# A change to a kernel

A Trainium2 kernel in Tile. Each change is traced through the code before it is run; then its result is given, and at the end why.

## The inputs

The reference program's inputs, by name, type and shape:

~~~text
x: float32 [8, 64, 64, 192]
L0_conv_W_in: float32 [768, 192]
L0_conv_conv_w: float32 [384, 1, 3, 3]
L0_conv_conv_b: float32 [384]
L0_conv_x_proj_weight: float32 [2, 70, 384]
L0_conv_A_logs: float32 [12]
L0_conv_Ds: float32 [12]
L0_conv_dt_bias: float32 [12]
L0_conv_init_states: float32 [12, 64, 32]
L0_conv_W_out: float32 [192, 384]
L0_conv_W1: float32 [768, 192]
L0_conv_b1: float32 [768]
L0_conv_W2: float32 [192, 768]
L0_conv_b2: float32 [192]
L1_conv_bn1_g: float32 [96]
L1_conv_bn1_b: float32 [96]
L1_conv_bn1_m: float32 [96]
L1_conv_bn1_v: float32 [96]
L1_conv_bn2_g: float32 [96]
L1_conv_bn2_b: float32 [96]
L1_conv_bn2_m: float32 [96]
L1_conv_bn2_v: float32 [96]
L1_conv_bn3_g: float32 [96]
L1_conv_bn3_b: float32 [96]
L1_conv_bn3_m: float32 [96]
L1_conv_bn3_v: float32 [96]
L1_conv_conv1_w: float32 [3, 3, 96, 96]
L1_conv_conv1_b: float32 [96]
L1_conv_conv2_w: float32 [3, 3, 96, 96]
L1_conv_conv2_b: float32 [96]
L1_conv_conv3_w: float32 [1, 1, 96, 96]
L1_conv_conv3_b: float32 [96]
L1_conv_ln_g: float32 [96]
L1_conv_ln_b: float32 [96]
L1_conv_in_proj_w: float32 [384, 96]
L1_conv_conv2d_w: float32 [3, 3, 1, 192]
L1_conv_conv2d_b: float32 [192]
L1_conv_x_proj_w: float32 [4, 38, 192]
L1_conv_dt_proj_w: float32 [4, 192, 6]
L1_conv_dt_proj_b: float32 [4, 192]
L1_conv_A_logs: float32 [4, 192, 16]
L1_conv_Ds: float32 [4, 192]
L1_conv_out_norm_g: float32 [192]
L1_conv_out_norm_b: float32 [192]
L1_conv_out_proj_w: float32 [96, 192]
~~~

## The kernel

This version passes the check below. Parts that the changes do not touch are left out, as marked.

~~~python
from contextlib import ExitStack
import concourse.bass as bass
import concourse.tile as tile
from concourse import mybir
from concourse.bass import ds
from concourse.masks import make_identity, make_upper_triangular
from concourse._compat import with_exitstack
F32 = mybir.dt.float32
BF16 = mybir.dt.bfloat16
AF = mybir.ActivationFunctionType
ALU = mybir.AluOpType
PSUM = bass.MemoryType.PSUM
DRAM = bass.MemoryType.DRAM
HH = WW = 64
L = HH * WW
PW = WW + 2
C = 192
CH = C // 2
NB = L // 512
RB = 512 // WW
TAPS = [(dy, dx) for dy in range(3) for dx in range(3)]
INNER0 = 384
NJ = INNER0 // 128
NH, HP, N0 = 6, 64, 32
# ... lines 25 to 30 stand in the diff
UD = 128 // NS
UN = 128 // UD
NXP = 4 * NS + 2 * RK
def reversed_free(ap):
    part, (step, n) = ap.ap
    return bass.AP(ap.tensor, ap.offset + (n - 1) * step, [list(part), [-step, n]])
def wh(ap):
    return ap.rearrange("p (h w) -> p w h", h=HH)
def wh_to_hw(ap):
    return ap.rearrange("p (w h) -> p h w", w=WW)
def bcast(ap, axis, n):
    ap = ap.unsqueeze(axis)
    shape = list(ap.shape)
    shape[axis] = n
    return ap.to_broadcast(shape)
def clear_border(nc, pad):
    nc.gpsimd.memset(pad[:, 0, :], 0.0)
    nc.gpsimd.memset(pad[:, PW - 1, :], 0.0)
    nc.gpsimd.memset(pad[:, 1 : PW - 1, 0:1], 0.0)
    nc.gpsimd.memset(pad[:, 1 : PW - 1, PW - 1 : PW], 0.0)
def softplus(nc, out, x, a, b):
    nc.vector.scalar_tensor_tensor(a, x, -1.0, x, ALU.mult, ALU.min)
    nc.scalar.activation(a, a, AF.Exp)
    nc.vector.tensor_scalar_add(b, a, 1.0)
    nc.vector.scalar_tensor_tensor(a, b, 1.0, a, ALU.subtract, ALU.subtract)
    nc.scalar.activation(b, b, AF.Ln)
    nc.vector.tensor_sub(b, b, a)
    nc.vector.scalar_tensor_tensor(out, x, 0.0, b, ALU.max, ALU.add)
def diagonals(nc, out, ident, w):
    for t in range(len(TAPS)):
        nc.vector.tensor_scalar_mul(out[:, t, :], ident, w[:, t : t + 1])
def layer0(tc, B, x, p, x1d):
# ... lines 63 to 89 stand in the diff
        make_upper_triangular(nc, tri, val=1.0, diag=True)
        after = cp.tile([128, 128], F32, tag="after", name="after")
        nc.gpsimd.memset(after, 1.0)
        nc.vector.tensor_sub(after, after, tri)
        ones = cp.tile([128, N0], F32, tag="ones", name="ones")
        nc.gpsimd.memset(ones, 1.0)
# ... lines 96 to 322 stand in the diff
        cp = top.enter_context(tc.tile_pool(name="c1", bufs=1))
        dp = top.enter_context(tc.tile_pool(name="d1", bufs=1, space=DRAM))
        def const(src, shape, tag):
            t = cp.tile(shape, F32, tag=tag, name=tag)
            nc.sync.dma_start(out=t, in_=src)
            return t
        k = {}
        for n in ("conv1_w", "conv2_w"):
            k[n] = p[n]
        k["conv3_w"] = const(p["conv3_w"], [CH, CH], "conv3_w")
        k["conv3_b"] = const(p["conv3_b"].unsqueeze(1), [CH, 1], "conv3_b")
        k["in_proj"] = const(p["in_proj"], [CH, 2 * DI], "in_proj")
        k["out_a"] = const(p["out_proj"][0:128], [128, CH], "out_a")
        k["out_b"] = const(p["out_proj"][128:DI], [DI - 128, CH], "out_b")
        k["xp"] = const(p["xp"].rearrange("g t p m -> p g t m"), [128, 2, 3, NXP], "xp")
        k["dtw"] = cp.tile([NXP, 2, 3, 128], F32, tag="dtw", name="dtw")
        nc.sync.dma_start(out=k["dtw"][4 * NS : NXP], in_=p["dtw"].rearrange("g r t m -> r g t m"))
        k["dtb"] = const(p["dtb"].rearrange("g t p -> p g t"), [128, 2, 3], "dtb")
        ds2 = const(p["ds"].rearrange("g t p -> p g t"), [128, 2, 3], "ds2")
        neg_a = const(p["a_logs"].rearrange("g t p u -> p g t u"), [128, 2, 3, UN], "neg_a")
        nc.scalar.activation(neg_a, neg_a, AF.Exp)
        nc.vector.tensor_scalar_mul(neg_a, neg_a, -1.0)
        k["neg_a"] = neg_a
        k["dsum"] = cp.tile([128, 3], F32, tag="dsum", name="dsum")
        nc.vector.tensor_add(k["dsum"], ds2[:, 0, :], ds2[:, 1, :])
        nc.vector.tensor_add(k["dsum"][:, 0:1], k["dsum"][:, 0:1], k["dsum"][:, 1:2])
        for n in ("ln_g", "ln_b"):
            k[n] = const(p[n].unsqueeze(1), [CH, 1], n)
        for n, rows in (("a", slice(0, 128)), ("b", slice(128, DI))):
            size = rows.stop - rows.start
            for v in ("out_norm_g", "out_norm_b"):
                k[v + n] = const(p[v][rows].unsqueeze(1), [size, 1], v + n)
        k["eps"] = cp.tile([128, 1], F32, tag="eps", name="eps")
        nc.gpsimd.memset(k["eps"], 1e-5)
        k["one"] = cp.tile([128, 1], F32, tag="one", name="one")
        nc.gpsimd.memset(k["one"], 1.0)
        k["minus"] = cp.tile([128, 1], F32, tag="minus", name="minus")
        nc.gpsimd.memset(k["minus"], -1.0)
        for i, bias in (("1", None), ("2", "conv1_b"), ("3", "conv2_b")):
            g, b, m, v = (const(p[f"bn{i}_{n}"].unsqueeze(1), [CH, 1], f"bn{i}_{n}") for n in "gbmv")
            nc.scalar.activation(v, v, AF.Sqrt, bias=k["eps"][:CH])
            nc.vector.reciprocal(v, v)
            nc.vector.tensor_mul(g, g, v)
            if bias is None:
                nc.vector.tensor_scalar_mul(m, m, -1.0)
            else:
                cb = const(p[bias].unsqueeze(1), [CH, 1], bias)
                nc.vector.tensor_sub(m, cb, m)
            nc.vector.tensor_mul(m, m, g)
            nc.vector.tensor_add(b, b, m)
            k["s" + i], k["t" + i] = g, b
        ident = cp.tile([128, 128], F32, tag="ident", name="ident")
        make_identity(nc, ident)
        k["ident"] = ident
        for n, size in (("m96", CH), ("m192", DI)):
            k[n] = cp.tile([128, 128], F32, tag=n, name=n)
            nc.gpsimd.memset(k[n], 1.0 / size)
        k["spread"] = cp.tile([96, 4, 128], BF16, tag="spread", name="spread")
        fold = cp.tile([128, 32], F32, tag="fold", name="fold")
        nc.vector.tensor_copy(fold, ident[:, 0:32])
        for r in range(1, 4):
            nc.vector.tensor_add(fold, fold, ident[:, 32 * r : 32 * (r + 1)])
        for j in range(4):
            nc.vector.tensor_copy(
                k["spread"][:, j, :].rearrange("p (n c) -> p n c", c=UD), bcast(fold[:96, UD * j : UD * (j + 1)], 1, NS)
            )
        col = cp.tile([128, UD], F32, tag="col", name="col")
        nc.vector.tensor_copy(col, ident[:, 0:UD])
        for n in range(1, NS):
            nc.vector.tensor_add(col, col, ident[:, UD * n : UD * (n + 1)])
        k["gather"] = cp.tile([128, 4, 32], F32, tag="gather", name="gather")
        nc.gpsimd.memset(k["gather"], 0.0)
        for j in range(4):
            nc.vector.tensor_copy(k["gather"][:, j, UD * j : UD * (j + 1)], col)
        k["dba"] = const(p["dw_b"][0:128].unsqueeze(1), [128, 1], "dba")
        k["dbb"] = cp.tile([128, 1], F32, tag="dbb", name="dbb")
        for half in range(2):
            nc.sync.dma_start(out=k["dbb"][half * 64 : (half + 1) * 64], in_=p["dw_b"][128:DI].unsqueeze(1))
        k["diag_a"] = dp.tile([128, 9, 128], F32, tag="diag_a", name="diag_a")
        k["diag_b"] = dp.tile([64, 9, 128], F32, tag="diag_b", name="diag_b")
        with tc.tile_pool(name="dw1", bufs=1) as tp:
# ... lines 404 to 407 left out
            da = tp.tile([128, 9, 128], F32, tag="da", name="da")
            diagonals(nc, da, ident, dwa)
            nc.sync.dma_start(out=k["diag_a"], in_=da)
            db = tp.tile([64, 9, 128], F32, tag="db", name="db")
            for half in range(2):
                diagonals(nc, db[:, :, half * 64 : (half + 1) * 64], ident[:64, :64], dwb)
            nc.sync.dma_start(out=k["diag_b"], in_=db)
        k["xn"] = dp.tile([CH, L], F32, tag="xn", name="xn")
        with tc.For_i(0, B, 1) as b:
            image1(tc, x1d[ds(b, 1)].rearrange("o c l -> (o c) l"), out[ds(b, 1)].rearrange("o g c l -> (o g) c l"), k)
def image1(tc, x1, out, k):
    nc = tc.nc
    short = x1.rearrange("(i g) l -> g i l", g=2)
    conv_branch(tc, x1[0:CH], short[0], out[0], k)
    with tc.tile_pool(name="u1", bufs=1) as up, tc.tile_pool(name="y1", bufs=1) as yp:
        u = [up.tile([128, L], F32, tag=f"u{t}", name=f"u{t}") for t in range(3)]
        scan_inputs(tc, x1[CH:C], u, k)
        y = [yp.tile([128, L], F32, tag=f"y{t}", name=f"y{t}") for t in range(2)]
        nc.scalar.activation(y[0], u[0], AF.Copy, scale=k["dsum"][:, 0:1])
        nc.scalar.activation(y[1], u[2], AF.Copy, scale=k["dsum"][:, 2:3])
        selective_scan(tc, u, y, k)
        scan_outputs(tc, y, short[1], out[1], k)
def conv_branch(tc, xl, short, out, k):
    nc = tc.nc
    def conv(ps, pad, w, r):
        for t, (dy, dx) in enumerate(TAPS):
            nc.tensor.matmul(
                ps.rearrange("p (h w) -> p h w", w=WW), lhsT=w[:, t, :],
                rhs=pad[:, r * RB + dy : (r + 1) * RB + dy, dx : dx + WW], start=t == 0, stop=t == 8,
            )
    def inner(pad, r, n=RB):
        return pad[:, 1 + r * RB : 1 + r * RB + n, 1 : 1 + WW]
    with (
        tc.tile_pool(name="pad1", bufs=1) as padp,
        tc.tile_pool(name="a1", bufs=3) as ap,
        tc.tile_pool(name="ps1a", bufs=2, space=PSUM) as pp,
    ):
        w1 = padp.tile([CH, 9, CH], F32, tag="w1", name="w1")
        nc.sync.dma_start(out=w1, in_=k["conv1_w"])
        w2 = padp.tile([CH, 9, CH], F32, tag="w2", name="w2")
        nc.sync.dma_start(out=w2, in_=k["conv2_w"])
        pa = padp.tile([CH, PW, PW], F32, tag="pa", name="pa")
        pb = padp.tile([CH, PW, PW], F32, tag="pb", name="pb")
        clear_border(nc, pa)
        clear_border(nc, pb)
        for q in range(4):
            xt = ap.tile([CH, L // 4], F32, tag="xt", name="xt")
            nc.sync.dma_start(out=xt, in_=xl[:, q * L // 4 : (q + 1) * L // 4])
            nc.scalar.activation(
                inner(pa, 2 * q, 2 * RB), xt.rearrange("p (h w) -> p h w", w=WW), AF.Identity, scale=k["s1"], bias=k["t1"]
            )
        for r in range(NB):
            ps = pp.tile([CH, 512], F32, tag="c1", name="ps_c1")
            conv(ps, pa, w1, r)
            nc.scalar.activation(
                inner(pb, r), ps.rearrange("p (h w) -> p h w", w=WW), AF.Relu, scale=k["s2"], bias=k["t2"]
            )
        for r in range(NB):
            cols = slice(r * 512, (r + 1) * 512)
            sh = ap.tile([CH, 512], F32, tag="sh", name="sh")
            nc.sync.dma_start(out=sh, in_=short[:, cols])
            ps = pp.tile([CH, 512], F32, tag="c2", name="ps_c2")
            conv(ps, pb, w2, r)
            y = ap.tile([CH, 512], F32, tag="y", name="y")
            nc.scalar.activation(y, ps, AF.Relu, scale=k["s3"], bias=k["t3"])
            ps = pp.tile([CH, 512], F32, tag="c3", name="ps_c3")
            nc.tensor.matmul(ps, lhsT=k["conv3_w"], rhs=y, start=True, stop=True)
            o = ap.tile([CH, 512], F32, tag="o", name="o")
            nc.scalar.activation(o, ps, AF.Relu, bias=k["conv3_b"])
            nc.vector.tensor_add(o, o, sh)
            nc.sync.dma_start(out=out[:, cols], in_=o)
def scan_inputs(tc, xr, u, k):
    nc = tc.nc
    with (
        tc.tile_pool(name="pad2", bufs=1) as padp,
        tc.tile_pool(name="b1", bufs=2) as bp,
        tc.tile_pool(name="ps1b", bufs=2, space=PSUM) as pp,
    ):
        pa = padp.tile([128, PW, PW], F32, tag="pa", name="pa")
        pb = padp.tile([DI - 128, PW, PW], F32, tag="pb", name="pb")
        diag_a = padp.tile([128, 9, 128], F32, tag="diag_a", name="diag_a")
        nc.sync.dma_start(out=diag_a, in_=k["diag_a"])
        diag_b = padp.tile([64, 9, 128], F32, tag="diag_b", name="diag_b")
        nc.sync.dma_start(out=diag_b, in_=k["diag_b"])
        clear_border(nc, pa)
        clear_border(nc, pb)
        for r in range(NB):
            cols = slice(r * 512, (r + 1) * 512)
            xt = bp.tile([CH, 512], F32, tag="xt", name="xt", bufs=3)
            nc.sync.dma_start(out=xt, in_=xr[:, cols])
            xn = normalized(nc, bp, pp, [xt], [k["m96"][:CH, :CH]], k)[0]
            nc.vector.tensor_scalar(xn, xn, k["ln_g"], k["ln_b"], ALU.mult, ALU.add)
            nc.scalar.dma_start(out=k["xn"][:, cols], in_=xn)
            for pad, c0, c1 in ((pa, 0, 128), (pb, 128, DI)):
                ps = pp.tile([128, 512], F32, tag="in", name="ps_in")
                nc.tensor.matmul(ps[: c1 - c0], lhsT=k["in_proj"][:, c0:c1], rhs=xn, start=True, stop=True)
                nc.vector.tensor_copy(
                    pad[:, 1 + r * RB : 1 + (r + 1) * RB, 1 : 1 + WW],
                    ps[: c1 - c0].rearrange("p (h w) -> p h w", w=WW),
                )
        for r in range(NB):
            cols, rows = slice(r * 512, (r + 1) * 512), slice(r * RB, (r + 1) * RB)
            for pad, diag in ((pa, diag_a), (pb, diag_b)):
                ps = pp.tile([128, 512], F32, tag="cv", name="ps_cv")
                psv = ps.rearrange("p (h w) -> p h w", w=WW)
                for t, (dy, dx) in enumerate(TAPS):
                    nc.tensor.matmul(
                        psv, lhsT=diag[:, t, :], rhs=pad[:, r * RB + dy : (r + 1) * RB + dy, dx : dx + WW],
                        start=t == 0, stop=t == 8,
                    )
                if pad is pa:
                    nc.scalar.activation(u[0][:, cols], ps, AF.Silu, bias=k["dba"])
                    nc.scalar.activation(wh_to_hw(u[1])[:, rows, :], psv, AF.Silu, bias=k["dba"])
                else:
                    lo, hi = slice(0, 64), slice(64, 128)
                    nc.scalar.activation(u[2][lo, cols], ps[lo], AF.Silu, bias=k["dbb"][lo])
                    nc.scalar.activation(wh_to_hw(u[2][hi])[:, rows, :], psv[hi], AF.Silu, bias=k["dbb"][hi])
def normalized(nc, sb, pp, xs, means, k):
    n = max(x.shape[0] for x in xs)
    ps = pp.tile([128, 512], F32, tag="mean", name="ps_mean")
    for i, (x, m) in enumerate(zip(xs, means)):
        nc.tensor.matmul(ps[:n], lhsT=m, rhs=x, start=i == 0, stop=i == len(xs) - 1)
    outs, squares = [], []
    for i, x in enumerate(xs):
        o = sb.tile([x.shape[0], 512], F32, tag=f"nrm{i}", name=f"nrm{i}")
        nc.vector.tensor_sub(o, x, ps[: x.shape[0]])
        s = sb.tile([x.shape[0], 512], F32, tag=f"sq{i}", name=f"sq{i}")
        nc.scalar.activation(s, o, AF.Square)
        outs.append(o)
        squares.append(s)
    ps = pp.tile([128, 512], F32, tag="mean", name="ps_var")
    for i, (x, m) in enumerate(zip(squares, means)):
        nc.tensor.matmul(ps[:n], lhsT=m, rhs=x, start=i == 0, stop=i == len(xs) - 1)
    rstd = sb.tile([n, 512], F32, tag="rstd", name="rstd")
    nc.scalar.activation(rstd, ps[:n], AF.Sqrt, bias=k["eps"][:n])
    nc.vector.reciprocal(rstd, rstd)
    for o in outs:
        nc.vector.tensor_mul(o, o, rstd[: o.shape[0]])
    return outs
def selective_scan(tc, u, y, k):
# ... lines 548 to 550 left out
    halves = [slice(q * 512, (q + 1) * 512) for q in range(LC // 512)]
    steps = [(0, s) for s in range(L // LC)] + [(1, s) for s in reversed(range(L // LC))]
    tiles = [(m, t) for m in range(len(steps)) for t in (0, 2, 1)]
    places = [(j, 2 * half + r) for half in range(2) for j in range(4) for r in range(2)]
# ... lines 555 to 557 left out
    def repeated(rows, inner):
        n = rows.shape[0]
        row, col = [list(d) for d in rows.ap]
        dims = [row, [0, 128 // n]] if inner else [[0, 128 // n], row]
        return bass.AP(rows.tensor, rows.offset, dims + [col])
    with (
        tc.tile_pool(name="w1", bufs=1) as wp,
        tc.tile_pool(name="n1", bufs=2) as np_,
        tc.tile_pool(name="carry", bufs=2) as cp,
        tc.tile_pool(name="dr1", bufs=2, space=DRAM) as dp,
        tc.tile_pool(name="ps1w", bufs=2, space=PSUM) as pw,
        tc.tile_pool(name="ps1y", bufs=1, space=PSUM) as py,
        tc.tile_pool(name="ps1n", bufs=2, space=PSUM) as pn,
    ):
        rows_of, bc_of, delta_of, du_of, carries, accs = {}, {}, {}, {}, {}, {}
        dAs, dBs, hcs = {}, {}, {}
        def project(m):
            g, s = steps[m]
            lo = s * LC
            rows = wp.tile([NXP, LC], F32, tag="rows", name="rows")
            for here in halves:
                ps = pn.tile([128, 512], F32, tag="n", name="ps_xp")
                for t in range(3):
                    pin(nc.tensor.matmul(
                        ps[:NXP], lhsT=k["xp"][:, g, t, :], rhs=u[t][:, lo + here.start : lo + here.stop],
                        start=t == 0, stop=t == 2,
                    ))
                pin(nc.scalar.copy(rows[:, here], ps[:NXP]))
                yield
            bcd = dp.tile([4 * NS, LC], F32, tag="bcd", name="bcd")
            pin(nc.sync.dma_start(out=bcd, in_=rows[0 : 4 * NS]))
            rows_of[m] = rows, bcd
            yield
        def lay(m, e):
            got = []
            for i in range(2):
                t = wp.tile([128, LC], F32, tag=f"bc{i}{e}", name=f"bc{i}{e}")
                at = NS * (2 * i + e)
# ... lines 596 to 598 left out
        def prepare(n):
            m, t = tiles[n]
            g, s = steps[m]
            rows = rows_of[m][0]
            bias = k["dtb"][:, g, t : t + 1]
# ... lines 604 to 687 left out
        def collect(n):
# ... lines 689 to 691 left out
            if t == 1:
                yv, av = wh(y[0])[:, lo // HH : (lo + LC) // HH, :], acc.rearrange("p (w h) -> p w h", h=HH)
            else:
                yv, av = y[t // 2][:, lo : lo + LC], acc
# ... lines 696 to 712 left out
        for q in range(U + BEHIND):
            n, at = divmod(q, UN)
# ... lines 715 to 739 left out
def scan_outputs(tc, y, short, out, k):
    nc = tc.nc
    with (
        tc.tile_pool(name="e1", bufs=2) as ep,
        tc.tile_pool(name="ps1e", bufs=2, space=PSUM) as pp,
    ):
        for r in range(NB):
            cols, rows = slice(r * 512, (r + 1) * 512), slice(r * RB, (r + 1) * RB)
# ... lines 748 to 770 left out
def vision_mamba_pair_kernel(ctx: ExitStack, tc: tile.TileContext, x: bass.AP, p0: dict, p1: dict, out: bass.AP):
    B = x.shape[0]
    scratch = ctx.enter_context(tc.tile_pool(name="x1", bufs=1, space=DRAM))
    x1 = scratch.tile([B, C, L], F32, tag="x1", name="x1")
# ... lines 775 to 792 left out
def _layer1_arrays(np, g):
    same = [f"bn{i}_{n}" for i in (1, 2, 3) for n in "gbmv"]
# ... lines 795 to 806 left out
    d["ds"], d["dtb"] = tiles(g("Ds")), tiles(g("dt_proj_b"))
    a = tiles(g("A_logs")).reshape(2, 3, UN, UD, NS)
    d["a_logs"] = a.transpose(0, 1, 4, 3, 2).reshape(2, 3, 128, UN)
    xp = np.zeros((2, 3, 128, NXP), g("x_proj_w").dtype)
# ... lines 811 to 827 left out
def kernel(**inputs):
# ... lines 829 to 834 left out
    B = given["x"].shape[0]
# ... lines 836 to 843 left out
        return nc.dram_tensor(name, a.shape, _mybir.dt.from_np(a.dtype), kind="ExternalInput").ap()
# ... lines 845 to 852 left out
~~~

## The check

Each version is built for the chip and then run in the instruction-level simulator with its race detector on. The run must end, and the outputs must be finite and agree with the reference within bounds. A version can fail by a data race, a semaphore race, a deadlock, NaN or inf, wrong values, a read of memory that it has not written, or a refusal by the build. The simulator fills memory that was never written with NaN and refuses most reads of bytes that still belong to an earlier tile. Tile gives a tile its slot at its first write; tiles of one tag take their slots in the order in which the code first writes them, while other ready work may be reordered; a deadlock over slots is found when the kernel is built.

## Change 1, to the kernel above

~~~diff
--- before.py
+++ after.py
@@ -25,6 +25,7 @@
 Q = 128
 NC = L // Q
 GC = 8
+NP0 = 2 * N0 + NH
 HID = 4 * C
 DI, NS, RK = 192, 16, 6
 LC = 1024
@@ -63,27 +64,30 @@
     nc = tc.nc
     with ExitStack() as top:
         cp = top.enter_context(tc.tile_pool(name="c0", bufs=1))
+        dp = top.enter_context(tc.tile_pool(name="d0", bufs=1, space=DRAM))
         def const(src, shape, tag):
             t = cp.tile(shape, F32, tag=tag, name=tag)
             nc.sync.dma_start(out=t, in_=src)
             return t
-        w_in = const(p["w_in"].rearrange("(a p) m -> p a m", p=CH), [CH, 2, 2 * INNER0], "w_in")
+        k = {}
+        k["w_in"] = const(p["w_in"].rearrange("(a p) m -> p a m", p=CH), [CH, 2, 2 * INNER0], "w_in")
         cw = const(p["cw"].rearrange("(j p) t -> p j t", p=128), [128, NJ, 9], "cw")
-        cb = const(p["cb"].rearrange("(j p) -> p j", p=128), [128, NJ], "cb")
-        xp = const(p["xp"].rearrange("(j p) k m -> p j k m", p=128), [128, NJ, 2, 2 * N0 + NH], "xp")
-        w_out = const(p["w_out"].rearrange("(j p) m -> p j m", p=128), [128, NJ, C], "w_out")
-        w1 = const(p["w1"].rearrange("(a p) m -> p a m", p=CH), [CH, 2, HID], "w1")
-        b1 = const(p["b1"].rearrange("(f p) -> p f", p=128), [128, HID // 128], "b1")
-        w2 = const(p["w2"].rearrange("(f p) m -> p f m", p=128), [128, HID // 128, C], "w2")
-        b2 = const(p["b2"].rearrange("(a p) -> p a", p=CH), [CH, 2], "b2")
-        h0 = const(p["h0"], [2 * N0, NH * HP], "h0")
+        k["cb"] = const(p["cb"].rearrange("(j p) -> p j", p=128), [128, NJ], "cb")
+        k["xp"] = const(p["xp"].rearrange("(j p) k m -> p j k m", p=128), [128, NJ, 2, NP0], "xp")
+        k["w_out"] = const(p["w_out"].rearrange("(j p) m -> p j m", p=128), [128, NJ, C], "w_out")
+        k["w1"] = const(p["w1"].rearrange("(a p) m -> p a m", p=CH), [CH, 2, HID], "w1")
+        k["b1"] = const(p["b1"].rearrange("(f p) -> p f", p=128), [128, HID // 128], "b1")
+        k["w2"] = const(p["w2"].rearrange("(f p) m -> p f m", p=128), [128, HID // 128, C], "w2")
+        k["b2"] = const(p["b2"].rearrange("(a p) -> p a", p=CH), [CH, 2], "b2")
+        k["h0"] = const(p["h0"], [2 * N0, NH * HP], "h0")
         neg_a = const(p["a_logs"].partition_broadcast(128), [128, 2 * NH], "neg_a")
-        dtb = const(p["dt_bias"].partition_broadcast(128), [128, 2 * NH], "dtb")
-        dk = const(p["ds"].rearrange("k (j p) -> p k j", p=128), [128, 2, NJ], "dk")
+        k["dtb"] = const(p["dt_bias"].partition_broadcast(128), [128, 2 * NH], "dtb")
+        skip = const(p["ds"].partition_broadcast(128), [128, 2, INNER0], "skip")
         nc.scalar.activation(neg_a, neg_a, AF.Exp)
         nc.vector.tensor_scalar_mul(neg_a, neg_a, -1.0)
-        dsum = cp.tile([128, NJ], F32, tag="dsum", name="dsum")
-        nc.vector.tensor_add(dsum, dk[:, 0, :], dk[:, 1, :])
+        k["neg_a"] = neg_a
+        nc.vector.tensor_add(skip[:, 0, :], skip[:, 0, :], skip[:, 1, :])
+        k["skip"] = skip[:, 0, :]
         ident = cp.tile([128, 128], F32, tag="ident", name="ident")
         make_identity(nc, ident)
         tri = cp.tile([128, 128], F32, tag="tri", name="tri")
@@ -96,227 +100,259 @@
         diag = cp.tile([128, NJ, 9, 128], F32, tag="diag", name="diag")
         for j in range(NJ):
             diagonals(nc, diag[:, j], ident, cw[:, j, :])
-        k = {
-            "w_in": w_in, "cb": cb, "xp": xp, "w_out": w_out, "w1": w1, "b1": b1, "w2": w2, "b2": b2, "h0": h0,
-            "neg_a": neg_a, "dtb": dtb, "dsum": dsum, "ident": ident, "tri": tri, "after": after, "ones": ones,
-            "diag": diag,
-        }
+        k.update(ident=ident, tri=tri, after=after, ones=ones, diag=diag)
+        k["xrows"] = dp.tile([L, INNER0], F32, tag="xrows", name="xrows")
+        k["prows"] = dp.tile([L, 2, NP0], F32, tag="prows", name="prows")
+        k["yrows"] = [dp.tile([L, INNER0], F32, tag=f"yrows{d}", name=f"yrows{d}") for d in range(2)]
         with tc.For_i(0, B, 1) as b:
             image0(tc, x[ds(b, 1)].rearrange("o c l -> (o c) l"), x1d[ds(b, 1)].rearrange("o c l -> (o c) l"), k)
 def image0(tc, x, x1, k):
-    nc = tc.nc
-    w_in, diag, cb = k["w_in"], k["diag"], k["cb"]
-    with tc.tile_pool(name="xc0", bufs=1) as xcp, tc.tile_pool(name="y0", bufs=1) as yp:
-        xc = xcp.tile([128, NJ, L], F32, tag="xc", name="xc")
-        with (
-            tc.tile_pool(name="xt0", bufs=1) as xtp,
-            tc.tile_pool(name="pad0", bufs=2) as padp,
-            tc.tile_pool(name="ps0a", bufs=4, space=PSUM) as pp,
-        ):
-            xt = xtp.tile([CH, 2, L], F32, tag="xt", name="xt")
+    with tc.tile_pool(name="ps0", bufs=8, space=PSUM) as pp:
+        conv0(tc, pp, x, k)
+        ssd(tc, pp, k)
+        mlp0(tc, pp, x, x1, k)
+def token_rows(rows, d, c, n):
+    width = 1
+    for v in rows.shape[1:]:
+        width *= v
+    out = []
+    for half in range(2):
+        if d == 0:
+            at, step, chunk = c * Q + half * Q // 2, 1, Q
+        else:
+            at, step, chunk = c * Q // HH + half, WW, Q // HH
+        out.append((at * width, [[step * width, Q // 2], [chunk * width, n]]))
+    return out
+def conv0(tc, pp, x, k):
+    nc = tc.nc
+    with tc.tile_pool(name="pad0", bufs=1) as padp, tc.tile_pool(name="v0", bufs=2) as vp:
+        pads = [[padp.tile([128, RB + 2, PW], F32, tag=f"pad{j}{i}", name=f"pad{j}{i}") for i in range(2)] for j in range(NJ)]
+        for j in range(NJ):
+            for i in range(2):
+                nc.gpsimd.memset(pads[j][i], 0.0)
+        def project(r):
+            xt = vp.tile([CH, 2, 512], F32, tag="xt", name="xt", bufs=3)
+            nc.sync.dma_start(out=xt, in_=x[:, r * 512 : (r + 1) * 512].rearrange("(a p) l -> p a l", p=CH))
+            for j in range(NJ):
+                ps = pp.tile([128, 512], F32, tag="n", name="ps_in")
+                for a in range(2):
+                    nc.tensor.matmul(
+                        ps, lhsT=k["w_in"][:, a, j * 128 : (j + 1) * 128], rhs=xt[:, a, :], start=a == 0, stop=a == 1
+                    )
+                psv = ps.rearrange("p (h w) -> p h w", w=WW)
+                nc.vector.tensor_copy(pads[j][r % 2][:, 1 : 1 + RB, 1 : 1 + WW], psv)
+                if r > 0:
+                    nc.vector.tensor_copy(pads[j][(r - 1) % 2][:, 1 + RB, 1 : 1 + WW], psv[:, 0, :])
+        def convolve(r):
+            xc = vp.tile([128, NJ, 512], F32, tag="xc", name="xc")
+            for j in range(NJ):
+                pad = pads[j][r % 2]
+                if r == NB - 1:
+                    nc.gpsimd.memset(pad[:, 1 + RB, :], 0.0)
+                ps = pp.tile([128, 512], F32, tag="n", name="ps_cv")
+                for t, (dy, dx) in enumerate(TAPS):
+                    nc.tensor.matmul(
+                        ps.rearrange("p (h w) -> p h w", w=WW), lhsT=k["diag"][:, j, t, :],
+                        rhs=pad[:, dy : dy + RB, dx : dx + WW], start=t == 0, stop=t == 8,
+                    )
+                nc.scalar.activation(xc[:, j, :], ps, AF.Silu, bias=k["cb"][:, j : j + 1])
+                if r + 1 < NB:
+                    nc.gpsimd.tensor_copy(pads[j][(r + 1) % 2][:, 0, 1 : 1 + WW], pad[:, RB, 1 : 1 + WW])
+            return xc
+        def turn(r, xc):
+            xo = vp.tile([128, 4, INNER0], F32, tag="xo", name="xo")
+            po = vp.tile([128, 4, 2, NP0], F32, tag="po", name="po")
             for q in range(4):
-                cols = slice(q * L // 4, (q + 1) * L // 4)
-                nc.sync.dma_start(out=xt[:, :, cols], in_=x[:, cols].rearrange("(a p) l -> p a l", p=CH))
-            for j in range(NJ):
-                pad = padp.tile([128, PW, PW], F32, tag="pad", name="pad")
-                clear_border(nc, pad)
-                for r in range(NB):
-                    ps = pp.tile([128, 512], F32, tag="in", name="ps_in")
-                    for a in range(2):
-                        nc.tensor.matmul(
-                            ps, lhsT=w_in[:, a, j * 128 : (j + 1) * 128], rhs=xt[:, a, r * 512 : (r + 1) * 512],
-                            start=a == 0, stop=a == 1,
-                        )
-                    nc.vector.tensor_copy(
-                        pad[:, 1 + r * RB : 1 + (r + 1) * RB, 1 : 1 + WW], ps.rearrange("p (h w) -> p h w", w=WW)
-                    )
-                for r in range(NB):
-                    ps = pp.tile([128, 512], F32, tag="cv", name="ps_cv")
-                    for t, (dy, dx) in enumerate(TAPS):
-                        nc.tensor.matmul(
-                            ps.rearrange("p (h w) -> p h w", w=WW), lhsT=diag[:, j, t, :],
-                            rhs=pad[:, r * RB + dy : (r + 1) * RB + dy, dx : dx + WW],
-                            start=t == 0, stop=t == 8,
-                        )
-                    nc.scalar.activation(xc[:, j, r * 512 : (r + 1) * 512], ps, AF.Silu, bias=cb[:, j : j + 1])
-        y = yp.tile([128, NJ, L], F32, tag="y", name="y")
-        for j in range(NJ):
-            nc.scalar.activation(y[:, j, :], xc[:, j, :], AF.Copy, scale=k["dsum"][:, j : j + 1])
-        ssd(tc, xc, y, k)
-        with (
-            tc.tile_pool(name="m0", bufs=2) as mp,
-            tc.tile_pool(name="ps0c", bufs=8, space=PSUM) as pp,
-        ):
-            for r in range(NB):
-                cols = slice(r * 512, (r + 1) * 512)
-                xt = mp.tile([CH, 2, 512], F32, tag="xt", name="xt", bufs=3)
-                nc.sync.dma_start(out=xt, in_=x[:, cols].rearrange("(a p) l -> p a l", p=CH))
+                here = slice(q * 128, (q + 1) * 128)
+                ps = pp.tile([128, INNER0], F32, tag="n", name="ps_x")
                 for j in range(NJ):
-                    ps = pp.tile([128, 512], F32, tag="ps", name="ps_z")
-                    for a in range(2):
-                        nc.tensor.matmul(
-                            ps, lhsT=w_in[:, a, INNER0 + j * 128 : INNER0 + (j + 1) * 128], rhs=xt[:, a, :],
-                            start=a == 0, stop=a == 1,
-                        )
-                    zs = mp.tile([128, 512], F32, tag="zs", name="zs")
-                    nc.scalar.activation(zs, ps, AF.Silu)
-                    nc.vector.tensor_mul(y[:, j, cols], y[:, j, cols], zs)
-                o = mp.tile([CH, 2, 512], F32, tag="o", name="o")
-                for m in range(2):
-                    ps = pp.tile([128, 512], F32, tag="ps", name="ps_o")
-                    for j in range(NJ):
-                        nc.tensor.matmul(
-                            ps[:CH], lhsT=k["w_out"][:, j, m * CH : (m + 1) * CH], rhs=y[:, j, cols],
-                            start=j == 0, stop=j == NJ - 1,
-                        )
-                    nc.vector.tensor_add(o[:, m, :], ps[:CH], xt[:, m, :])
-                NF = HID // 128
-                h1 = mp.tile([128, NF, 512], F32, tag="h1", name="h1")
-                for f in range(NF):
-                    ps = pp.tile([128, 512], F32, tag="ps", name="ps_h")
-                    for a in range(2):
-                        nc.tensor.matmul(
-                            ps, lhsT=k["w1"][:, a, f * 128 : (f + 1) * 128], rhs=o[:, a, :], start=a == 0, stop=a == 1
-                        )
-                    nc.scalar.activation(h1[:, f, :], ps, AF.Silu, bias=k["b1"][:, f : f + 1])
-                for m in range(2):
-                    ps = pp.tile([128, 512], F32, tag="ps", name="ps_m")
-                    for f in range(NF):
-                        nc.tensor.matmul(
-                            ps[:CH], lhsT=k["w2"][:, f, m * CH : (m + 1) * CH], rhs=h1[:, f, :],
-                            start=f == 0, stop=f == NF - 1,
-                        )
-                    nc.vector.scalar_tensor_tensor(
-                        o[:, m, :], ps[:CH], k["b2"][:, m : m + 1], o[:, m, :], ALU.add, ALU.add
-                    )
-                nc.sync.dma_start(out=x1[:, cols].rearrange("(a p) l -> p a l", p=CH), in_=o)
-def ssd(tc, xc, y, k):
-    nc = tc.nc
-    xp, ident, tri = k["xp"], k["ident"], k["tri"]
+                    nc.tensor.transpose(ps[:, j * 128 : (j + 1) * 128], xc[:, j, here], k["ident"])
+                nc.scalar.copy(xo[:, q, :], ps)
+                ps = pp.tile([128, 2, NP0], F32, tag="n", name="ps_p")
+                for j in range(NJ):
+                    nc.tensor.matmul(ps, lhsT=xc[:, j, here], rhs=k["xp"][:, j], start=j == 0, stop=j == NJ - 1)
+                nc.vector.tensor_copy(po[:, q], ps)
+            rows = slice(r * 512, (r + 1) * 512)
+            nc.sync.dma_start(out=k["xrows"][rows].rearrange("(q p) c -> p q c", p=128), in_=xo)
+            nc.sync.dma_start(out=k["prows"][rows].rearrange("(q p) k m -> p q (k m)", p=128), in_=po.rearrange("p q k m -> p q (k m)"))
+        project(0)
+        for r in range(NB):
+            if r + 1 < NB:
+                project(r + 1)
+            turn(r, convolve(r))
+def ssd(tc, pp, k):
+    nc = tc.nc
+    ident, tri = k["ident"], k["tri"]
     K2 = 2 * NH
-    def tokens(ap, d, c):
-        if d == 0:
-            return ap[:, c * Q : (c + 1) * Q]
-        return wh(ap)[:, c * Q // HH : (c + 1) * Q // HH, :]
-    def split(ap, d):
-        return ap if d == 0 else ap.rearrange("p (w h) -> p w h", h=HH)
-    with (
-        tc.tile_pool(name="g0", bufs=1) as gp,
-        tc.tile_pool(name="s0", bufs=2) as sp,
-        tc.tile_pool(name="ps0w", bufs=2, space=PSUM) as pw,
-        tc.tile_pool(name="ps0n", bufs=4, space=PSUM) as pn,
-    ):
+    def half(t, i):
+        return t[i * Q // 2 : (i + 1) * Q // 2]
+    with tc.tile_pool(name="g0", bufs=2) as gp, tc.tile_pool(name="s0", bufs=2) as sp:
         H = sp.tile([2 * N0, NH, HP], F32, tag="H", name="H")
         nc.scalar.copy(H, k["h0"].rearrange("n (h p) -> n h p", p=HP))
         for g in range(NC // GC):
-            xg = gp.tile([128, NJ, GC * Q], F32, tag="xg", name="xg")
-            for j in range(NJ):
-                w0 = g * GC * Q // HH
-                nc.scalar.copy(xg[:, j, :].rearrange("p (w h) -> p w h", h=HH), wh(xc[:, j, :])[:, w0 : w0 + GC * Q // HH, :])
-            def inputs(j, d, ci):
-                if d == 0:
-                    return xc[:, j, (g * GC + ci) * Q : (g * GC + ci + 1) * Q]
-                return xg[:, j, ci * Q : (ci + 1) * Q]
-            bt = gp.tile([128, GC, 2, N0], F32, tag="bt", name="bt")
-            ct = gp.tile([128, GC, 2, N0], F32, tag="ct", name="ct")
+            pg = gp.tile([128, GC, 2, NP0], F32, tag="pg", name="pg")
+            for d in range(2):
+                for i, (at, dims) in enumerate(token_rows(k["prows"], d, g * GC, GC)):
+                    src = bass.AP(k["prows"].tensor, k["prows"].offset + at + d * NP0, dims + [[1, NP0]])
+                    nc.sync.dma_start(out=half(pg, i)[:, :, d, :], in_=src)
+            both = gp.tile([128, GC, 2, 2, N0], F32, tag="both", name="both")
+            for i in range(2):
+                nc.scalar.copy(both[:, :, i], pg[:, :, :, i * N0 : (i + 1) * N0])
             dt = gp.tile([128, GC, K2], F32, tag="dt", name="dt")
-            for c2 in range(0, GC, 2):
-                ps = pn.tile([128, 2, 2, 2 * N0 + NH], F32, tag="n", name="ps_p")
-                for ci in range(2):
-                    for d in range(2):
-                        for j in range(NJ):
-                            nc.tensor.matmul(
-                                ps[:, ci, d, :], lhsT=inputs(j, d, c2 + ci), rhs=xp[:, j, d, :],
-                                start=j == 0, stop=j == NJ - 1,
-                            )
-                nc.scalar.copy(bt[:, c2 : c2 + 2], ps[:, :, :, 0:N0])
-                nc.scalar.copy(ct[:, c2 : c2 + 2], ps[:, :, :, N0 : 2 * N0])
-                nc.vector.tensor_add(
-                    dt[:, c2 : c2 + 2, :].rearrange("p c (d h) -> p c d h", d=2), ps[:, :, :, 2 * N0 :],
-                    bcast(k["dtb"].rearrange("p (d h) -> p d h", d=2), 1, 2),
-                )
             ta = gp.tile([128, GC * K2], F32, tag="ta", name="ta")
             tb = gp.tile([128, GC * K2], F32, tag="tb", name="tb")
+            nc.vector.tensor_add(
+                dt.rearrange("p c (d h) -> p c d h", d=2), pg[:, :, :, 2 * N0 :],
+                bcast(k["dtb"].rearrange("p (d h) -> p d h", d=2), 1, GC),
+            )
             dtf = dt.rearrange("p c k -> p (c k)")
             softplus(nc, dtf, dtf, ta, tb)
             da = gp.tile([128, GC, K2], F32, tag="da", name="da")
             nc.vector.tensor_mul(da, dt, bcast(k["neg_a"], 1, GC))
-            bT = gp.tile([2 * N0, GC, Q], F32, tag="bT", name="bT")
-            cT = gp.tile([2 * N0, GC, Q], F32, tag="cT", name="cT")
-            for src, dst in ((bt, bT), (ct, cT)):
-                for c4 in range(0, GC, 4):
-                    ps = pn.tile([2 * N0, 4, Q], F32, tag="n", name="ps_t")
-                    for ci in range(4):
-                        nc.tensor.transpose(ps[:, ci, :], src[:, c4 + ci].rearrange("p d n -> p (d n)"), ident)
-                    nc.scalar.copy(dst[:, c4 : c4 + 4, :], ps)
+            daf = da.rearrange("p c k -> p (c k)")
+            upto = gp.tile([128, GC, K2], F32, tag="upto", name="upto")
+            toend = gp.tile([128, GC, K2], F32, tag="toend", name="toend")
+            for out, w in ((upto, tri), (toend, k["after"])):
+                ps = pp.tile([128, GC * K2], F32, tag="n", name="ps_u")
+                nc.tensor.matmul(ps, lhsT=w, rhs=daf, start=True, stop=True)
+                nc.scalar.activation(out.rearrange("p c k -> p (c k)"), ps, AF.Exp)
+            nc.vector.tensor_mul(toend, toend, dt)
+            over = gp.tile([2 * N0, GC, NH], F32, tag="over", name="over")
+            ps = pp.tile([2 * N0, GC, NH], F32, tag="n", name="ps_o")
+            for d in range(2):
+                nc.tensor.matmul(
+                    ps[d * N0 : (d + 1) * N0], lhsT=k["ones"], rhs=da[:, :, d * NH : (d + 1) * NH], start=True, stop=True
+                )
+            nc.scalar.activation(over, ps, AF.Exp)
             for ci in range(GC):
                 c = g * GC + ci
+                X = sp.tile([128, 2, NH, HP], F32, tag="X", name="X", bufs=3)
+                for d in range(2):
+                    for i, (at, dims) in enumerate(token_rows(k["xrows"], d, c, 1)):
+                        src = bass.AP(k["xrows"].tensor, k["xrows"].offset + at, [dims[0], [1, INNER0]])
+                        nc.sync.dma_start(out=half(X, i)[:, d].rearrange("p h c -> p (h c)"), in_=src)
                 R = sp.tile([128, K2, Q], F32, tag="R", name="R")
                 nc.gpsimd.tensor_mul(R, bcast(tri, 1, K2), bcast(da[:, ci, :], 2, Q))
                 M = sp.tile([128, K2, Q], F32, tag="M", name="M")
+                for u in range(4):
+                    three = slice(3 * u, 3 * u + 3)
+                    ps = pp.tile([128, 3 * Q], F32, tag="n", name="ps_d")
+                    nc.tensor.matmul(
+                        ps, lhsT=k["after"], rhs=R[:, three, :].rearrange("p k t -> p (k t)"), start=True, stop=True
+                    )
+                    nc.scalar.activation(M[:, three, :].rearrange("p k t -> p (k t)"), ps, AF.Exp)
+                ps = pp.tile([2 * N0, 2, Q], F32, tag="n", name="ps_t")
+                for i in range(2):
+                    nc.tensor.transpose(ps[:, i, :], both[:, ci, i].rearrange("p d n -> p (d n)"), ident)
+                bc = sp.tile([2 * N0, 2, Q], F32, tag="bc", name="bc")
+                nc.scalar.copy(bc, ps)
+                gs = []
                 for d in range(2):
-                    ps = pw.tile([128, 2, 512], F32, tag="w", name="ps_d")
-                    for u in range(2):
-                        k0 = d * NH + u * 3
-                        nc.tensor.matmul(
-                            ps[:, u, : 3 * Q], lhsT=k["after"], rhs=R[:, k0 : k0 + 3, :].rearrange("p k t -> p (k t)"),
-                            start=True, stop=True,
-                        )
-                    nc.scalar.activation(
-                        M[:, d * NH : (d + 1) * NH, :].rearrange("p (u k) t -> p u (k t)", u=2), ps[:, :, : 3 * Q], AF.Exp
-                    )
-                ps = pw.tile([128, 2, 512], F32, tag="w", name="ps_e")
-                for d in range(2):
-                    for u in range(2):
-                        k0 = d * NH + u * 3
-                        nc.tensor.matmul(
-                            ps[d * N0 : (d + 1) * N0, u, : 3 * Q], lhsT=k["ones"],
-                            rhs=R[:, k0 : k0 + 3, :].rearrange("p k t -> p (k t)"), start=True, stop=True,
-                        )
-                E = sp.tile([2 * N0, NH, Q], F32, tag="E", name="E")
-                nc.scalar.activation(
-                    E.rearrange("p (u k) t -> p u (k t)", u=2), ps[: 2 * N0, :, : 3 * Q], AF.Exp
-                )
-                dec = sp.tile([2 * N0, NH], F32, tag="dec", name="dec")
-                nc.vector.tensor_copy(dec, E[:, :, Q - 1])
-                nc.vector.tensor_mul(E, E, bcast(cT[:, ci, :], 1, NH))
-                dtx = sp.tile([128, 2, NH, HP], F32, tag="dtx", name="dtx")
-                xw = sp.tile([128, 2, NH, HP], F32, tag="xw", name="xw", bufs=1)
+                    nd = slice(d * N0, (d + 1) * N0)
+                    ps = pp.tile([128, Q], F32, tag="n", name="ps_g")
+                    nc.tensor.matmul(ps, lhsT=bc[nd, 0, :], rhs=bc[nd, 1, :], start=True, stop=True)
+                    gs.append(ps)
                 for d in range(2):
                     kd = slice(d * NH, (d + 1) * NH)
-                    ps = pn.tile([128, NH, HP], F32, tag="n", name="ps_x")
-                    for j in range(NJ):
-                        nc.tensor.transpose(
-                            ps[:, 2 * j : 2 * j + 2, :].rearrange("p h c -> p (h c)"), inputs(j, d, ci), ident
-                        )
-                    nc.vector.tensor_mul(dtx[:, d], ps, bcast(dt[:, ci, kd], 2, HP))
-                    nc.vector.tensor_mul(xw[:, d], dtx[:, d], bcast(M[:, kd, Q - 1], 2, HP))
-                    ps = pn.tile([128, Q], F32, tag="n", name="ps_g")
-                    nd = slice(d * N0, (d + 1) * N0)
-                    nc.tensor.matmul(ps, lhsT=bT[nd, ci, :], rhs=cT[nd, ci, :], start=True, stop=True)
                     G = sp.tile([128, Q], F32, tag="G", name="G")
-                    nc.vector.tensor_mul(G, ps, tri)
+                    nc.vector.tensor_mul(G, gs[d], tri)
                     nc.vector.tensor_mul(M[:, kd, :], M[:, kd, :], bcast(G, 1, NH))
+                dtx = sp.tile([128, 2, NH, HP], F32, tag="dtx", name="dtx")
+                xw = sp.tile([128, 2, NH, HP], F32, tag="xw", name="xw")
+                heads = "p d h c -> p (d h) c"
+                nc.vector.tensor_mul(dtx.rearrange(heads), X.rearrange(heads), bcast(dt[:, ci, :], 2, HP))
+                nc.vector.tensor_mul(xw.rearrange(heads), X.rearrange(heads), bcast(toend[:, ci, :], 2, HP))
+                yo = sp.tile([128, 2, NH, HP], F32, tag="yo", name="yo")
+                hs = []
                 for d in range(2):
                     nd = slice(d * N0, (d + 1) * N0)
-                    ps = pn.tile([128, NJ, Q], F32, tag="n", name="ps_y")
-                    for h in range(NH):
-                        out = ps[(h % 2) * HP : (h % 2 + 1) * HP, h // 2, :]
-                        nc.tensor.matmul(out, lhsT=dtx[:, d, h, :], rhs=M[:, d * NH + h, :], start=True, stop=False)
-                        nc.tensor.matmul(out, lhsT=H[nd, h, :], rhs=E[nd, h, :], start=False, stop=True)
-                    for j in range(NJ):
-                        yv = tokens(y[:, j, :], d, c)
-                        nc.vector.tensor_add(yv, split(ps[:, j, :], d), yv)
-                ps = pn.tile([2 * N0, NH, HP], F32, tag="n", name="ps_h")
+                    ps = pp.tile([128, NH, HP], F32, tag="n", name="ps_h")
+                    nc.tensor.matmul(
+                        ps.rearrange("p h c -> p (h c)"), lhsT=bc[nd, 1, :],
+                        rhs=H[nd].rearrange("p h c -> p (h c)"), start=True, stop=True,
+                    )
+                    hs.append(ps)
                 for d in range(2):
-                    nc.tensor.matmul(
-                        ps[d * N0 : (d + 1) * N0].rearrange("p h c -> p (h c)"), lhsT=bt[:, ci, d, :],
+                    nc.vector.tensor_mul(yo[:, d], hs[d], bcast(upto[:, ci, d * NH : (d + 1) * NH], 2, HP))
+                ps = pp.tile([2 * N0, NH, HP], F32, tag="n", name="ps_s")
+                for d in range(2):
+                    nc.tensor.matmul(
+                        ps[d * N0 : (d + 1) * N0].rearrange("p h c -> p (h c)"), lhsT=pg[:, ci, d, 0:N0],
                         rhs=xw[:, d].rearrange("p h c -> p (h c)"), start=True, stop=True,
                     )
                 Hn = sp.tile([2 * N0, NH, HP], F32, tag="H", name="Hn")
-                nc.vector.tensor_mul(Hn, H, bcast(dec, 2, HP))
+                nc.vector.tensor_mul(Hn, H, bcast(over[:, ci, :], 2, HP))
                 nc.vector.tensor_add(Hn, ps, Hn)
                 H = Hn
+                for d in range(2):
+                    ps = pp.tile([128, NH, HP], F32, tag="n", name="ps_y")
+                    for h in range(NH):
+                        nc.tensor.matmul(ps[:, h, :], lhsT=M[:, d * NH + h, :], rhs=dtx[:, d, h, :], start=True, stop=True)
+                    nc.vector.tensor_add(yo[:, d], ps, yo[:, d])
+                    y = k["yrows"][d]
+                    for i, (at, dims) in enumerate(token_rows(y, d, c, 1)):
+                        dst = bass.AP(y.tensor, y.offset + at, [dims[0], [1, INNER0]])
+                        nc.sync.dma_start(out=dst, in_=half(yo, i)[:, d].rearrange("p h c -> p (h c)"))
+def mlp0(tc, pp, x, x1, k):
+    nc = tc.nc
+    NF = HID // 128
+    with tc.tile_pool(name="m0", bufs=2) as mp:
+        for r in range(NB):
+            cols = slice(r * 512, (r + 1) * 512)
+            xt = mp.tile([CH, 2, 512], F32, tag="xt", name="xt", bufs=3)
+            nc.sync.dma_start(out=xt, in_=x[:, cols].rearrange("(a p) l -> p a l", p=CH))
+            rows = []
+            for src, tag in ((k["yrows"][0], "ya"), (k["yrows"][1], "yb"), (k["xrows"], "yc")):
+                t = mp.tile([128, 4, INNER0], F32, tag=tag, name=tag)
+                nc.sync.dma_start(out=t, in_=src[cols].rearrange("(q p) c -> p q c", p=128))
+                rows.append(t)
+            y, yb, yc = rows
+            nc.gpsimd.tensor_mul(yc, yc, bcast(k["skip"], 1, 4))
+            nc.vector.tensor_add(y, y, yb)
+            nc.vector.tensor_add(y, y, yc)
+            for q in range(4):
+                ps = pp.tile([128, INNER0], F32, tag="n", name="ps_z")
+                for a in range(2):
+                    nc.tensor.matmul(
+                        ps, lhsT=xt[:, a, q * 128 : (q + 1) * 128], rhs=k["w_in"][:, a, INNER0:], start=a == 0, stop=a == 1
+                    )
+                zs = mp.tile([128, INNER0], F32, tag="zs", name="zs")
+                nc.scalar.activation(zs, ps, AF.Silu)
+                nc.vector.tensor_mul(y[:, q, :], y[:, q, :], zs)
+            gT = mp.tile([128, NJ, 512], F32, tag="gT", name="gT")
+            for j in range(NJ):
+                ps = pp.tile([128, 4, 128], F32, tag="n", name="ps_t")
+                for q in range(4):
+                    nc.tensor.transpose(ps[:, q, :], y[:, q, j * 128 : (j + 1) * 128], k["ident"])
+                nc.scalar.copy(gT[:, j, :], ps.rearrange("p q t -> p (q t)"))
+            o = mp.tile([CH, 2, 512], F32, tag="o", name="o")
+            for m in range(2):
+                ps = pp.tile([128, 512], F32, tag="n", name="ps_o")
+                for j in range(NJ):
+                    nc.tensor.matmul(
+                        ps[:CH], lhsT=k["w_out"][:, j, m * CH : (m + 1) * CH], rhs=gT[:, j, :],
+                        start=j == 0, stop=j == NJ - 1,
+                    )
+                nc.vector.tensor_add(o[:, m, :], ps[:CH], xt[:, m, :])
+            h1 = mp.tile([128, NF, 512], F32, tag="h1", name="h1")
+            for f in range(NF):
+                ps = pp.tile([128, 512], F32, tag="n", name="ps_h")
+                for a in range(2):
+                    nc.tensor.matmul(
+                        ps, lhsT=k["w1"][:, a, f * 128 : (f + 1) * 128], rhs=o[:, a, :], start=a == 0, stop=a == 1
+                    )
+                nc.scalar.activation(h1[:, f, :], ps, AF.Silu, bias=k["b1"][:, f : f + 1])
+            for m in range(2):
+                ps = pp.tile([128, 512], F32, tag="n", name="ps_m")
+                for f in range(NF):
+                    nc.tensor.matmul(
+                        ps[:CH], lhsT=k["w2"][:, f, m * CH : (m + 1) * CH], rhs=h1[:, f, :],
+                        start=f == 0, stop=f == NF - 1,
+                    )
+                nc.vector.scalar_tensor_tensor(
+                    o[:, m, :], ps[:CH], k["b2"][:, m : m + 1], o[:, m, :], ALU.add, ALU.add
+                )
+            nc.sync.dma_start(out=x1[:, cols].rearrange("(a p) l -> p a l", p=CH), in_=o)
 def layer1(tc, B, x1d, p, out):
     nc = tc.nc
     with ExitStack() as top:
~~~

### Trace

1. Hunks in order.
- Hunk 1 adds `NP0 = 2*32+6 = 70`.
- Hunk 2 adds DRAM pool `d0`, fills `k`, and replaces `dk`/`dsum` by `skip` [128,2,384].
- Hunk 3 adds DRAM tiles `xrows` [4096,384], `prows` [4096,2,70] and `yrows0/1`. One PSUM pool `ps0` (bufs=8, tag `n`) serves `conv0`, a token-major `ssd` and `mlp0`. `conv0` uses rolling pads [128,10,66], and `token_rows` builds the DRAM patterns.

2. `skip`. The old `const` read `p["ds"].rearrange("k (j p) -> p k j", p=128)`, so `ds` is [2,384]. Its broadcast is [128,2,384], and the sum is written before the loop.

3. Pads. Can a halo row be stale or overwritten early? The order is project(0), project(1), convolve(0), turn(0), project(2), convolve(1), and so on.
- r=0 uses pad0: row 0 is zero from the memset, rows 1..8 come from project(0), row 9 from project(1) via `psv[:, 0, :]`. convolve(0) then copies pad0 row 8 into pad1 row 0.
- project(2) rewrites pad0 rows 1..8 after that copy in code order and writes pad1 row 9. convolve(1) finds rows 0..9 correct.
- r=4: row 0 comes from convolve(3), row 9 from project(5).
- r=7 uses pad1, whose row 9 still holds project(6)'s first row; `if r == NB - 1: memset(pad[:, 1 + RB, :], 0.0)` clears it.
- Columns 0 and 65 keep their zeros, and the memsets repeat for each image. GpSimd touches SBUF only.

4. `turn`. `ps_x` is 384×4 = 1536 B, one bank, and takes three fp32 transposes in disjoint columns; nothing accumulates. `ps_p` is 140 fp32, `out[token,(d m)]` summed over j from `start=j == 0`. Row r*512+q*128+p of `xrows` and `prows` receives token p of slice q. All 4096 rows are written before `ssd`.

5. `token_rows`.
- d=0: row = c*128 + half*64 + p, chunk step 128.
- d=1: old token index is w*64+h, so chunk c covers w=2c, 2c+1 at memory row h*64+w. The code has `at = c*Q//HH + half` = 2c+half, step 64 rows over 64 partitions, chunk step 2.
- c=31, half=1: the last row is 63+63*64 = 4095, in bounds.
- `pg`, g=3, d=1: at = 48+half, chunk 7 adds 14, giving w ≤ 63. The offset `d*NP0`+69 stays within width 140.
- For `yrows[1]`, w covers 0..63 once each, so `mlp0` reads only written rows.
These patterns are built from the tile's own `.tensor`, like `repeated` over `bcd`. Tile tracks accesses per tile, so write and read of each DRAM tile stay ordered.

6. Arithmetic. `tri[s,t]` = 1 for s≤t, and `after[s,t]` = 1 for s>t.
- `upto[t]` = exp Σ_{s≤t} da, which is the old `E` before the factor C.
- `toend[t]` = exp Σ_{s>t} da times dt. The old `M[:, kd, Q-1]` was exp Σ_{s>s'} da, multiplied by `dtx`, so `xw` agrees.
- `over` = exp of the whole-chunk sum, the old `dec`.
- `both[:, ci, i]` is (d n) for B (i=0) and C (i=1); after transposing, `bc[nd,0]` is B and `bc[nd,1]` is C. `G[s,t]` = B_s·C_t is masked by `tri`.
- `ps_y[t,p]` = Σ_s M[s,t]·dtx[s,p]; `hs[t]` = C_t·H with the old `H`, read before `H = Hn`.
- The state update uses `pg[:, ci, d, 0:N0]` = B[token,n] as lhsT.
Since da ≤ 0, every exponent is bounded and no inf arises.

7. Row tiles. `gs` and `hs` use lhsT and rhs at partitions 0 (d=0) and 32 (d=1), both operands matching. The Trainium skill, "PSUM — Partial Sum Buffer", warns that writes from different row tiles into one bank collide. Here each d allocates its own `ps` inside the loop and both stay live in `gs`/`hs` until read, so they sit in separate banks. Could a row-32 matmul follow a row-0 one in a reused slot? Reuse waits on the release, which follows the earlier tile's reader. `ps_o` and `ps_s` use K=128 and write quadrants 0 and 1, which are independent. `ps_y` has six single matmuls, each start and stop, in disjoint columns; a start clears bits only, so earlier columns keep their data.

8. Slots. Tag `n` has 8 banks, and the largest tile is 2 KiB. At most two tiles are held past their producer (`gs`, `hs`), and their readers need nothing from later PSUM tiles. `H` has 2 slots: `Hn` is written while `H` is live, and the previous state's readers were issued a chunk earlier. `G` is consumed at once. `yo` is written after `hs` and released by its four DMAs. No cycle forms.

9. Operand legality. `tensor_mul(yo[:, d], hs[d], ...)`, `tensor_add(yo[:, d], ps, ...)` and `tensor_add(Hn, ps, Hn)` each have one PSUM input. Two-SBUF-input ops (`Hn`/`over`, `X`/`dt`, `y`/`yb`) all start at partition 0. The widest matmul output is 512 columns, with `ps_z` at 384. The `rhs=da[:, :, d*NH:...]` is an [8,6] pattern, matching the output's free shape. `both[:, :, i]` and the `dt` add have three free dims, as the old `bt`/`dt` forms had. The `pg` DMA has partition plus two dims on each side with a contiguous last dim. All DMAs are fp32 to fp32 and none touches PSUM.

10. SBUF per partition. Constants: w_in 6144, xp 1680, w_out 2304, w1 6144, w2 4608, h0 1536, skip 3072, diag 13824, plus small tiles, about 42 KiB.
- `conv0`: pads 6×2640, xt 3×4096, xc 2×6144, xo 2×6144, po 2×2240, about 57 KB.
- `ssd`: g0 about 2×(4480+4096+2500) = 22 KB. s0 has H 3072, X 9216, R 12288, M 12288, bc 2048, G 1024, and dtx, xw, yo 6144 each, 58 KB.
- `mlp0`: xt 12288, ya/yb/yc 36864, zs 3072, gT 12288, o 8192, h1 24576, 97 KB.
Each phase lies far below 208 KiB.

11. `mlp0`. y = y0 + y1 + x·skip, gated by `zs[token,c]` from `lhsT=xt[:, a, q*128:...]` and `w_in[:, a, INNER0:]`. `gT[:, j]` returns channels to partitions with tokens in (q t) order, matching `cols`. The remainder repeats the removed block. In the next image, writes to `xrows` follow these reads across the loop's back-edge barrier.

12. Weighing. No fault was traced in halos, indices, arithmetic, banks or space. The riskiest new accesses are the hand-built scatter into `yrows`, closed by `at = c * Q // HH + half` naming each row once, and the row-tile matmuls, closed by the per-d `ps = pp.tile(...)`. A builder refusal of some new pattern remains the residual risk. The forecast is a pass.

Verdict before the run: it passes the check (chance of passing: 77 in 100).

### Result

The version passed the check. It also gave the right result on a Trainium2 chip.

## Why change 1 passed

A near version failed with a data race:

~~~text
PsumBankConflict: PSUM bank conflict (core 0): PE WRITE(ps_g_1023) and the earlier PE WRITE(ps_g_1023) both use PSUM bank 0, partitions 0-31, and nothing orders them: the earlier instruction is PE instruction #467 and engine PE is only synchronized with PE instructions through #466. PSUM collision: two Tensor Engine matmuls from different row tiles (stationary operands at SBUF partitions 0 and 32, tiling mode 32x128) write the same PSUM bank quadrant (partitions 0-127 and 0-127) without ordering. The PE array runs different row tiles of one tiling mode concurrently; on trn2 this is NRT error 1004 (PSUM_COLLISION) at 4 or more fp32 columns per matmul and silently wrong sums at 1-2 columns.
[cut]
~~~

From that version to this one (the hunks that bear on the fault; 2 others are left out):

~~~diff
--- before.py
+++ after.py
@@ -247,13 +247,15 @@
                 bc = sp.tile([2 * N0, 2, Q], F32, tag="bc", name="bc")
                 nc.scalar.copy(bc, ps)
-                ps = pp.tile([128, 2, Q], F32, tag="n", name="ps_g")
+                gs = []
                 for d in range(2):
                     nd = slice(d * N0, (d + 1) * N0)
-                    nc.tensor.matmul(ps[:, d, :], lhsT=bc[nd, 0, :], rhs=bc[nd, 1, :], start=True, stop=True)
-                G = sp.tile([128, 2, Q], F32, tag="G", name="G")
-                nc.vector.tensor_mul(G, ps, bcast(tri, 1, 2))
+                    ps = pp.tile([128, Q], F32, tag="n", name="ps_g")
+                    nc.tensor.matmul(ps, lhsT=bc[nd, 0, :], rhs=bc[nd, 1, :], start=True, stop=True)
+                    gs.append(ps)
                 for d in range(2):
                     kd = slice(d * NH, (d + 1) * NH)
-                    nc.vector.tensor_mul(M[:, kd, :], M[:, kd, :], bcast(G[:, d, :], 1, NH))
+                    G = sp.tile([128, Q], F32, tag="G", name="G")
+                    nc.vector.tensor_mul(G, gs[d], tri)
+                    nc.vector.tensor_mul(M[:, kd, :], M[:, kd, :], bcast(G, 1, NH))
                 dtx = sp.tile([128, 2, NH, HP], F32, tag="dtx", name="dtx")
                 xw = sp.tile([128, 2, NH, HP], F32, tag="xw", name="xw")
~~~

The easiest place to break is the pair of K=32 matmuls in `ssd`. They take `lhsT=bc[nd, 0, :]` at SBUF partition 0 for d=0 and at partition 32 for d=1, so they run in different row tiles, and both write all 128 PSUM partitions.

The deciding rule is in the Trainium skill, "PSUM — Partial Sum Buffer": TensorE writes from different row tiles must not reach one bank and quadrant at once, and software has to keep them apart. The message agrees, including error 1004 at four or more fp32 columns.

The near version put both results in one tile, `pp.tile([128, 2, Q], ..., name="ps_g")`. That is 1024 B in one bank, written as `ps[:, d, :]`. The message names that pair: two writes of `ps_g_1023` in bank 0, with stationary operands at partitions 0 and 32 and nothing ordering them. That version on a chip: not run.

This version allocates `ps = pp.tile([128, Q], F32, tag="n", name="ps_g")` inside the d loop. Neither tile is read until both matmuls are issued, and each PSUM tile takes its own bank. The kernel before the change also had one `ps_g` tile per d. The `ps_h` matmuls, with operands at partitions 0 and 32 too, also have a tile per d in this version.

The trace in hindsight. Step 7 decided it. It applied the row-tile rule to `gs` and `hs` and closed it with the tile allocated per d, which is the line the near version lacked. Step 12 named the same risk.

Step 6 took the orientation of `tri` from the helper's name, since `make_upper_triangular` is not printed. Step 2 inferred the shape of `ds` from the old rearrange. Step 5 assumed that hand-built patterns on `xrows`, `prows` and `yrows` are tracked per tile. The pass settles these three and the doubt about a builder refusal.

To carry over. When a change has matmuls whose stationary operands start at different partitions (here 0 and 32 with K=32) and that write the same PSUM partitions, check that each writes its own PSUM tile. Disjoint columns of one bank do not keep them apart.
